# Attention phase: reworked reuse of the residual buffer, the normalisation statistics and the head outputs across batches

A Trainium2 kernel in raw Bass, reviewed for correctness before it was run.

## The reference

~~~python
import numpy as np
import jax
import jax.numpy as jnp
def _softmax(x, axis=-1):
    return jax.nn.softmax(x, axis=axis)
def _gelu(x):
    return jax.nn.gelu(x, approximate=True)
def _silu(x):
    return jax.nn.silu(x)
def _sigmoid(x):
    return jax.nn.sigmoid(x)
def _layernorm(x, axis=-1, eps=1e-05):
    m = jnp.mean(x, axis=axis, keepdims=True)
    v = jnp.var(x, axis=axis, keepdims=True)
    return (x - m) / jnp.sqrt(v + eps)
def _scatter_add(tgt, idx, src, axis=0):
    return tgt.at[idx].add(src)
def _segment_sum(src, seg, n):
    return jax.ops.segment_sum(src, seg, n)
kernel_name = 'mk_seq_postln_d1_jaxref_r4_983633'
def setup_inputs(seed: int=0):
    np.random.seed(seed)
    _w = jnp.asarray
    def _L0_attn_setup():
        import jax, jax.numpy as jnp
        import numpy as np
        NUM_HEADS = 16
        def _heads(t, B, L, nh, hd):
            return t.reshape(B, L, nh, hd).transpose(0, 2, 1, 3)
        def _attention(q, k, v, bias):
            hd = q.shape[-1]
            scores = jnp.einsum('bhqd,bhkd->bhqk', q, k) / jnp.sqrt(jnp.float32(hd))
            if bias is not None:
                scores = scores + bias[None, None]
            attn = jax.nn.softmax(scores, axis=-1)
            return jnp.einsum('bhqk,bhkd->bhqd', attn, v)
        key = jax.random.key(seed)
        ks = jax.random.split(key, 5)
        B, L, H = (4, 256, 256)
        s = 0.02
        return {'x': jax.random.normal(ks[0], (B, L, H), jnp.float32), 'Wq': jax.random.normal(ks[1], (H, H), jnp.float32) * s, 'Wkv_short': jax.random.normal(ks[2], (H, 2 * H), jnp.float32) * s, 'Wkv_long': jax.random.normal(ks[3], (H, 2 * H), jnp.float32) * s, 'Wo': jax.random.normal(ks[4], (H, H), jnp.float32) * s, 'mix_weight': jnp.float32(0.5), 'decay_factor': jnp.float32(0.95)}
    _L0_attn_in = _L0_attn_setup()
    def _L0_ffn_setup():
        import jax, jax.numpy as jnp
        import numpy as np
        from jax import lax
        T, B, I, M, O = (64, 64, 256, 256, 256)
        def _xavier(key, shape):
            fan_out, fan_in = shape
            limit = float(np.sqrt(6.0 / (fan_in + fan_out)))
            return jax.random.uniform(key, shape, jnp.float32, -limit, limit)
        key = jax.random.key(seed)
        ks = jax.random.split(key, 9)
        x = jax.random.normal(ks[0], (T, B, I), jnp.float32)
        return {'x': x, 'wf': _xavier(ks[1], (M, I)), 'uf': _xavier(ks[2], (M, M)), 'bf': jnp.zeros((M,), jnp.float32), 'wi': _xavier(ks[3], (M, I)), 'ui': _xavier(ks[4], (M, M)), 'bi': jnp.zeros((M,), jnp.float32), 'wc': _xavier(ks[5], (M, I)), 'uc': _xavier(ks[6], (M, M)), 'bc': jnp.zeros((M,), jnp.float32), 'wo': _xavier(ks[7], (O, I)), 'uo': _xavier(ks[8], (O, M)), 'bo': jnp.zeros((O,), jnp.float32), 'in_c': jnp.zeros((M,), jnp.float32)}
    _L0_ffn_in = _L0_ffn_setup()
    _d = {'L0_attn_x': _L0_attn_in['x'], 'L0_attn_Wq': _L0_attn_in['Wq'], 'L0_attn_Wkv_short': _L0_attn_in['Wkv_short'], 'L0_attn_Wkv_long': _L0_attn_in['Wkv_long'], 'L0_attn_Wo': _L0_attn_in['Wo'], 'L0_attn_mix_weight': _L0_attn_in['mix_weight'], 'L0_attn_decay_factor': _L0_attn_in['decay_factor'], 'L0_ffn_wf': _L0_ffn_in['wf'], 'L0_ffn_uf': _L0_ffn_in['uf'], 'L0_ffn_bf': _L0_ffn_in['bf'], 'L0_ffn_wi': _L0_ffn_in['wi'], 'L0_ffn_ui': _L0_ffn_in['ui'], 'L0_ffn_bi': _L0_ffn_in['bi'], 'L0_ffn_wc': _L0_ffn_in['wc'], 'L0_ffn_uc': _L0_ffn_in['uc'], 'L0_ffn_bc': _L0_ffn_in['bc'], 'L0_ffn_wo': _L0_ffn_in['wo'], 'L0_ffn_uo': _L0_ffn_in['uo'], 'L0_ffn_bo': _L0_ffn_in['bo'], 'L0_ffn_in_c': _L0_ffn_in['in_c']}
    _x0 = _d['L0_attn_x']
    _d['L0_attn_x'] = jax.random.normal(jax.random.fold_in(jax.random.key(seed), 1), (16, 512, 256), dtype=_x0.dtype)
    del _x0
    return _d
def reference(L0_attn_x, L0_attn_Wq, L0_attn_Wkv_short, L0_attn_Wkv_long, L0_attn_Wo, L0_attn_mix_weight, L0_attn_decay_factor, L0_ffn_wf, L0_ffn_uf, L0_ffn_bf, L0_ffn_wi, L0_ffn_ui, L0_ffn_bi, L0_ffn_wc, L0_ffn_uc, L0_ffn_bc, L0_ffn_wo, L0_ffn_uo, L0_ffn_bo, L0_ffn_in_c):
    def _L0_attn_ref(x, Wq, Wkv_short, Wkv_long, Wo, mix_weight, decay_factor):
        import jax, jax.numpy as jnp
        import numpy as np
        NUM_HEADS = 16
        def _heads(t, B, L, nh, hd):
            return t.reshape(B, L, nh, hd).transpose(0, 2, 1, 3)
        def _attention(q, k, v, bias):
            hd = q.shape[-1]
            scores = jnp.einsum('bhqd,bhkd->bhqk', q, k) / jnp.sqrt(jnp.float32(hd))
            if bias is not None:
                scores = scores + bias[None, None]
            attn = jax.nn.softmax(scores, axis=-1)
            return jnp.einsum('bhqk,bhkd->bhqd', attn, v)
        B, L, H = x.shape
        nh = NUM_HEADS
        hd = H // nh
        q = _heads(x @ Wq, B, L, nh, hd)
        kv_s = x @ Wkv_short
        k_s = _heads(kv_s[..., :H], B, L, nh, hd)
        v_s = _heads(kv_s[..., H:], B, L, nh, hd)
        pos = jnp.arange(L, dtype=jnp.float32)
        decay_bias = -jnp.abs(pos[None, :] - pos[:, None]) * (1.0 - decay_factor)
        out_short = _attention(q, k_s, v_s, decay_bias)
        kv_l = x @ Wkv_long
        k_l = _heads(kv_l[..., :H], B, L, nh, hd)
        v_l = _heads(kv_l[..., H:], B, L, nh, hd)
        out_long = _attention(q, k_l, v_l, None)
        alpha = jax.nn.sigmoid(mix_weight)
        out = alpha * out_short + (1.0 - alpha) * out_long
        out = out.transpose(0, 2, 1, 3).reshape(B, L, H)
        return out @ Wo
    def _L0_ffn_ref(x, wf, uf, bf, wi, ui, bi, wc, uc, bc, wo, uo, bo, in_c):
        import jax, jax.numpy as jnp
        import numpy as np
        from jax import lax
        T, B, I, M, O = (64, 64, 256, 256, 256)
        def _xavier(key, shape):
            fan_out, fan_in = shape
            limit = float(np.sqrt(6.0 / (fan_in + fan_out)))
            return jax.random.uniform(key, shape, jnp.float32, -limit, limit)
        batch = x.shape[1]
        c0 = jnp.broadcast_to(in_c, (batch, in_c.shape[0]))
        def step(c, xt):
            ft = jax.nn.sigmoid(xt @ wf.T + c @ uf.T + bf)
            it = jax.nn.sigmoid(xt @ wi.T + c @ ui.T + bi)
            gt = jnp.tanh(xt @ wc.T + c @ uc.T + bc)
            c = ft * c + it * gt
            return (c, None)
        c_final, _ = lax.scan(step, c0, x)
        h = jnp.tanh(jnp.einsum('tbi,oi->tbo', x, wo) + c_final @ uo.T + bo)
        return h
    x = L0_attn_x
    x = _layernorm(x + _L0_attn_ref(x, L0_attn_Wq, L0_attn_Wkv_short, L0_attn_Wkv_long, L0_attn_Wo, L0_attn_mix_weight, L0_attn_decay_factor), axis=-1)
    x = _layernorm(x + _L0_ffn_ref(x, L0_ffn_wf, L0_ffn_uf, L0_ffn_bf, L0_ffn_wi, L0_ffn_ui, L0_ffn_bi, L0_ffn_wc, L0_ffn_uc, L0_ffn_bc, L0_ffn_wo, L0_ffn_uo, L0_ffn_bo, L0_ffn_in_c), axis=-1)
    return x
_drawn_inputs = setup_inputs
def setup_inputs(seed=0):
    import zlib
    import numpy as np
    out = dict(_drawn_inputs(seed))
    spreads = {'L0_ffn_bf': (0.0, 0.731),
     'L0_ffn_bi': (0.0, 0.691),
     'L0_ffn_bc': (0.0, 0.1),
     'L0_ffn_bo': (0.0, 0.1),
     'L0_ffn_in_c': (0.0, 0.8)}
    factors = {'L0_attn_Wq': 8.0, 'L0_attn_Wkv_short': 7.28, 'L0_attn_Wkv_long': 8.0, 'L0_attn_Wo': 7.071}
    for name, (base, spread) in spreads.items():
        noise = np.random.default_rng([zlib.crc32(name.encode()), seed]).standard_normal(out[name].shape)
        drawn = base * np.exp(spread * noise) if base else spread * noise
        out[name] = jnp.asarray(drawn.astype(out[name].dtype))
    for name, factor in factors.items():
        out[name] = (out[name] * factor).astype(out[name].dtype)
    return out
~~~

## The kernel before

This version passed the check below.

Parts that the change does not touch are left out, as marked.

~~~python
import concourse.bass as bass
from concourse import mybir
from concourse.alu_op_type import AluOpType as ALU
from contextlib import ExitStack
F32 = mybir.dt.float32
F32R = mybir.dt.float32r
ACT = mybir.ActivationFunctionType
B, L, H = 16, 512, 256
P = 128
NH = 16
HD = H // NH
TC = L // P
KC = H // P
GH = 4
UNITS = 2 * NH // GH
SLOTS = UNITS * TC
RING = 4
AHEAD = 8
SCALE = 0.25
EPS = 1e-5
BIAS_ROW = 3 * HD
ZERO_ROW = BIAS_ROW + 4 * TC
MAX_ROW = ZERO_ROW + 1
ROWS = MAX_ROW + 2
VW = HD + 1
VHALF = 8 * VW + HD - 1
TASKS = {0: ("v", 2, 0), 3: ("v", 3, 0), 4: ("ot", 0, -1), 7: ("ot", 1, -1), 8: ("xt", 0, 1), 11: ("xt", 1, 1),
         12: ("kq", 0, 1), 15: ("kq", 1, 1), 16: ("kq", 2, 1), 19: ("wo", 0, -1), 20: ("wo", 1, -1),
         23: ("v", 0, 1), 24: ("v", 1, 1), 27: ("kq", 3, 1), 28: ("kq", 4, 1), 31: ("kq", 5, 1),
         2: ("pvt", UNITS - 1, -1)}
TASKS |= {4 * u + 6: ("pvt", u, 0) for u in range(UNITS - 1)}
TASKS |= {4 * u - 3: ("shift", u, 0) for u in range(1, UNITS)} | {SLOTS - 3: ("shift", 0, 1)}
COUNT = {"v": 4, "ot": 2, "wo": 2, "xt": 2, "kq": 6, "pvt": UNITS, "shift": UNITS}
def exists(b):
    return not isinstance(b, int) or 0 <= b < B
def wait(eng, sem, b, per, k):
    value = b * per + k
    if isinstance(value, int) and value <= 0:
        return
    eng.wait_ge(sem, value)
def bodies(eng, body):
    body(-1)
    body(0)
    with eng.Fori(1, B - 1) as b:
        body(b)
    body(B - 1)
    body(B)
def unit_of(b, u):
    return (b, u) if u < UNITS else (b + 1, u - UNITS)
def attention_phase(nc, x, x1, Wq, Wks, Wkl, Wo, mix, decay, ident, absdiff, qrows, krows, kab):
    ctx = ExitStack()
    with ctx:
        sb = lambda n, s, d=F32: ctx.enter_context(nc.sbuf_tensor(n, s, d))
        pb = lambda n, s: ctx.enter_context(nc.psum_tensor(n, s, F32))
        sem = lambda n: ctx.enter_context(nc.semaphore(n))
        w_hi, w_lo = sb("w_hi", [P, 4, KC, H], F32R), sb("w_lo", [P, 4, KC, H], F32R)
        wv_hi, wv_lo = sb("wv_hi", [P, KC, 2, 2, P], F32R), sb("wv_lo", [P, KC, 2, 2, P], F32R)
        x_in = sb("x_in", [P, TC, H])
        x_res = sb("x_res", [P, TC, H])
        xt_h, xt_l = sb("xt_h", [P, KC, L], F32R), sb("xt_l", [P, KC, L], F32R)
        kq_h, kq_l = sb("kq_h", [P, 3, 2, L], F32R), sb("kq_l", [P, 3, 2, L], F32R)
        k_op = [sb(f"k_op{i}", [ROWS, GH, L], F32R) for i in range(RING)]
        q_op = [sb(f"q_op{i}", [ROWS, GH, L], F32R) for i in range(RING)]
        vals = sb("vals", [P, TC, 2, 2, VHALF])
        probs = sb("probs", [P, 2, GH, L])
        maxes = sb("maxes", [P, 2, TC, GH])
        shift_row = sb("shift_row", [GH, 2, L], F32R)
        pv_sb = sb("pv_sb", [P, 2, L])
        rden, rdena = sb("rden", [P, 2, TC, GH]), sb("rdena", [P, 2, TC, GH])
        o_att = [sb(f"o_att{a}", [P, TC, NH, HD]) for a in range(2)]
        o_sum = sb("o_sum", [P, TC, H])
        ot_h, ot_l = sb("ot_h", [P, KC, L], F32R), sb("ot_l", [P, KC, L], F32R)
        res = sb("res", [P, TC, H])
        stats, mv = sb("stats", [P, TC, 6]), sb("mv", [P, TC, 2])
        veps, rstd, nmr = (sb(n, [P, TC]) for n in ("veps", "rstd", "nmr"))
        consts = sb("consts", [P, 3, TC])
        id_sb, id_r = sb("id_sb", [P, P]), sb("id_r", [P, P], F32R)
        dist = sb("dist", [P, P])
        dist_h, dist_l = sb("dist_h", [P, P], F32R), sb("dist_l", [P, P], F32R)
        small = sb("small", [P, 8])
        kab_sb = sb("kab_sb", [ROWS - BIAS_ROW, 4])
        NR = ROWS - BIAS_ROW
        stage = probs[:, :, :, :].rearrange("p a h n -> p (a h n)")
        st_q = stage[:, 0:512].rearrange("p (k n) -> p k n", k=KC)
        st_kv = [stage[:, 512 + 1024 * a:1536 + 1024 * a].rearrange("p (k n) -> p k n", k=KC) for a in range(2)]
        st_o = stage[:, 2560:3072].rearrange("p (k n) -> p k n", k=KC)
        rows_in = o_sum[:, :, :].rearrange("p t n -> p (t n)")
        rows_tmp = res[:, :, :].rearrange("p t n -> p (t n)")
        rows_out = ot_h[:, :, :].rearrange("p k n -> p (k n)")
        rows_h = ot_l[:, :, :].rearrange("p k n -> p (k n)")
        b_ps = [pb(f"b_ps{i}", [P, 2, L]) for i in range(2)]
        a_ps = [pb(f"a_ps{i}", [P, L]) for i in range(2)]
        pv_ps = pb("pv_ps", [P, L])
        work = pb("work", [P, L])
        const_in, rows_set, setup, ones_set, exp_mix = map(sem, ("const_in", "rows_set", "setup", "ones_set", "exp_mix"))
        x_loaded, res_loaded, x1_stored = map(sem, ("x_loaded", "res_loaded", "x1_stored"))
        k_loaded = [sem(f"k_loaded{i}") for i in range(RING)]
        q_loaded = [sem(f"q_loaded{i}") for i in range(RING)]
        shift_loaded = [sem(f"shift_loaded{i}") for i in range(2)]
        full = {n: sem(f"{n}_full") for n in COUNT}
        b_full, a_full, pv_full = map(sem, ("b_full", "a_full", "pv_full"))
        a_reduced, exp_done, pv_copied = map(sem, ("a_reduced", "exp_done", "pv_copied"))
        xt_hi, kq_hi, ot_hi = map(sem, ("xt_hi", "kq_hi", "ot_hi"))
        rden_done, rdena_done, osum_done, bn_done, mv_done = map(sem, ("rden_done", "rdena_done", "osum_done", "bn_done", "mv_done"))
        ln_step, normed = map(sem, ("ln_step", "normed"))
        done = {n: sem(f"{n}_done") for n in COUNT}
        N_SETUP = 30
        block = ctx.enter_context(nc.Block())
        @block.sync
        def _(sp):
            copy_words = lambda dst, src: sp.dma_start(dst.bitcast(F32), src.bitcast(F32))
            for dst, src in ((st_q, Wq.rearrange("(k p) n -> p k n", p=P)), (st_kv[0], Wkl.rearrange("(k p) n -> p k n", p=P)),
                             (st_kv[1], Wks.rearrange("(k p) n -> p k n", p=P)), (st_o, Wo.rearrange("(k p) n -> p k n", p=P)),
                             (id_sb[:, :], ident), (dist[:, :], absdiff),
                             (rows_in[0:NR, 0:L], krows), (rows_tmp[0:NR, 0:2 * L], qrows), (kab_sb[:, :], kab),
                             (small[:, 0:1], mix.unsqueeze(0).to_broadcast([P, 1])), (small[:, 1:2], decay.unsqueeze(0).to_broadcast([P, 1]))):
                sp.dma_start(dst, src).then_inc(const_in, 16)
            sp.wait_ge(setup, N_SETUP)
            for h in range(GH):
                for i in range(RING):
                    copy_words(q_op[i][BIAS_ROW:MAX_ROW, h, :], rows_h[0:NR - 2, 0:L]).then_inc(rows_set, 16)
                for i in range(RING):
                    copy_words(k_op[i][BIAS_ROW:ROWS, h, :], rows_out[0:NR, (1 - i % 2) * L:(2 - i % 2) * L]).then_inc(rows_set, 16)
            def load_rows(dst, h, part, half, pos, order, s):
                at = pos + HD * h
                for r, src in enumerate(order):
                    copy_words(dst[HD * r:HD * r + HD, h, :], src[at:at + HD, part, half, :]).then_inc(s, 16)
            def projected(b, n):
                if isinstance(b, int):
                    wait(sp, done["kq"], b, 6, n)
            def load_k(b, u, h):
                if exists(b):
                    g, att = u // 2, u % 2
                    if h == 0:
                        projected(b, 3 * (g // 2) + 2 * att + 1)
                        wait(sp, b_full, b, 2 * SLOTS, 8 * (u - RING + 1))
                    load_rows(k_op[u % RING], h, 2 * att, g // 2, 64 * (g % 2), (kq_h, kq_l, kq_h), k_loaded[u % RING])
            def load_q(b, g, h):
                if exists(b):
                    if h == 0:
                        projected(b, 3 * (g // 2) + 2)
                        wait(sp, b_full, b, 2 * SLOTS, 2 * (8 * g - 14))
                    load_rows(q_op[g], h, 1, g // 2, 64 * (g % 2), (kq_h, kq_h, kq_l), q_loaded[g])
            def body(b):
                for s in range(SLOTS):
                    if s % 4 == 0:
                        for h in range(GH):
                            load_k(*unit_of(b, s // 4 + 3), h)
                    if s % 8 == 2:
                        bb, u = unit_of(b, (s + 14) // 4)
                        for h in range(GH):
                            load_q(bb, u // 2, h)
                    if s in TASKS and TASKS[s][0] == "shift":
                        _, u, off = TASKS[s]
                        bb = b + off
                        if exists(bb):
                            wait(sp, done["shift"], bb, UNITS, u + 1)
                            for h in range(GH):
                                copy_words(q_op[u // 2][MAX_ROW + u % 2:MAX_ROW + u % 2 + 1, h, :],
                                           shift_row[h:h + 1, u % 2, :]).then_inc(shift_loaded[u % 2], 16)
            bodies(sp, body)
        @block.gpsimd
        def _(pool):
            for n, value in ((0, EPS), (1, -0.5), (2, -1.0)):
                pool.memset(consts[:, n, :], value).then_inc(ln_step, 1)
            pool.wait_ge(ln_step, 3)
            def body(b):
                bb = b - 1
                if exists(bb):
                    wait(pool, done["pvt"], bb, UNITS, UNITS)
                    pool.tensor_tensor(o_sum[:, :, :], o_att[0][:, :, :, :].rearrange("p t h d -> p t (h d)"),
                                       o_att[1][:, :, :, :].rearrange("p t h d -> p t (h d)"), ALU.add).then_inc(osum_done, 1)
                    wait(pool, mv_done, bb, TC, TC)
                    pool.tensor_tensor(veps[:, :], mv[:, :, 1], consts[:, 0, :], ALU.add).then_inc(ln_step, 1)
                    wait(pool, ln_step, bb, 4, 3 + 1)
                    pool.tensor_tensor(rstd[:, :], veps[:, :], consts[:, 1, :], ALU.pow).then_inc(ln_step, 1)
                    pool.tensor_tensor(nmr[:, :], mv[:, :, 0], consts[:, 2, :], ALU.mult).then_inc(ln_step, 1)
                    wait(pool, ln_step, bb, 4, 3 + 3)
                    pool.tensor_tensor(nmr[:, :], nmr[:, :], rstd[:, :], ALU.mult).then_inc(ln_step, 1)
            bodies(pool, body)
        @block.scalar
        def _(act):
            act.wait_ge(const_in, 11 * 16)
            act.activation(small[:, 2:3], small[:, 0:1], ACT.Exp, scale=-1.0).then_inc(exp_mix, 1)
            def exp_pair(b, s, hp):
                wait(act, b_full, b, 2 * SLOTS, 2 * s + hp + 1)
                wait(act, pv_full, b, SLOTS, s - 1)
                act.activation(probs[:, s % 2, 2 * hp:2 * hp + 2, :], b_ps[hp][:, :, :], ACT.Exp).then_inc(exp_done, 1)
            def body(b):
                for s in range(SLOTS):
                    if s == 1 and exists(b + 1):
                        act.dma_start(x_in[:, :, :], x[b + 1].rearrange("(t p) n -> p t n", p=P)).then_inc(x_loaded, 16)
                    if s == 21 and exists(b):
                        wait(act, done["wo"], b, 2, 0)
                        act.dma_start(x_res[:, :, :], x[b].rearrange("(t p) n -> p t n", p=P)).then_inc(res_loaded, 16)
                    if s == 25 and exists(b - 1):
                        wait(act, ln_step, b - 1, 4, 3 + 4)
                        for t in range(TC):
                            act.activation(res[:, t, :], res[:, t, :], ACT.Identity, bias=nmr[:, t:t + 1],
                                           scale=rstd[:, t:t + 1]).then_inc(normed, 1)
                        wait(act, normed, b - 1, TC, TC)
                        act.dma_start(x1[b - 1].rearrange("(t p) n -> p t n", p=P), res[:, :, :]).then_inc(x1_stored, 16)
                    if exists(b):
                        exp_pair(b, s, 0)
                        exp_pair(b, s, 1)
                    if s not in TASKS or not exists(b + TASKS[s][2]):
                        continue
                    kind, n, off = TASKS[s]
                    bb = b + off
                    if kind in ("xt", "kq", "ot"):
                        dst, ready, scale = {"xt": (xt_h[:, n % 2, :], xt_hi, 1.0), "ot": (ot_h[:, n % 2, :], ot_hi, 1.0),
                                             "kq": (kq_h[:, n % 3, n // 3, :], kq_hi, SCALE if n % 3 == 1 else 1.0)}[kind]
                        wait(act, full[kind], bb, COUNT[kind], n + 1)
                        act.activation(dst, work[:, :], ACT.Copy, scale=scale).then_inc(ready, 1)
                    if kind == "v":
                        wait(act, full["v"], bb, 4, n + 1)
                        if n == 2:
                            wait(act, pv_full, bb, SLOTS, 0)
                        for j in range(2):
                            src = work[:, 256 * j:256 * j + 256].rearrange("p (a h d) -> p a h d", a=2, d=HD)
                            dst = vals[:, 2 * (n % 2) + j, n // 2, :, 0:8 * VW].rearrange("p a (h e) -> p a h e", e=VW)[:, :, :, 0:HD]
                            act.activation(dst, src, ACT.Copy).then_inc(done["v"], 1)
            bodies(act, body)
            act.wait_ge(x1_stored, 16 * B)
        @block.vector
        def _(dve):
            step = [0]
            def chain(instruction):
                step[0] += 1
                instruction.then_inc(setup, 1)
                dve.wait_ge(setup, step[0])
            def split(hi, lo, value, factor=1.0):
                chain(dve.tensor_scalar(hi, value, factor, None, ALU.mult))
                chain(dve.scalar_tensor_tensor(lo, value, factor, hi.bitcast(F32), ALU.mult, ALU.subtract))
            dve.memset(vals[:, :, :, :, :], 1.0).then_inc(ones_set, 1)
            dve.wait_ge(const_in, 11 * 16)
            split(w_hi[:, 0, :, :], w_lo[:, 0, :, :], st_q)
            for a in range(2):
                split(w_hi[:, 1 + a, :, :], w_lo[:, 1 + a, :, :], st_kv[a][:, :, 0:H])
                for k in range(KC):
                    split(wv_hi[:, k, :, a, :], wv_lo[:, k, :, a, :], st_kv[a][:, k, H:2 * H].rearrange("p (f n) -> p f n", f=2))
            split(w_hi[:, 3, :, :], w_lo[:, 3, :, :], st_o)
            dve.wait_ge(exp_mix, 1)
            chain(dve.tensor_scalar(small[:, 3:4], small[:, 2:3], 1.0, None, ALU.add))
            chain(dve.reciprocal(small[:, 5:6], small[:, 3:4]))
            chain(dve.tensor_scalar(small[:, 4:5], small[:, 5:6], -1.0, 1.0, ALU.mult, ALU.add))
            chain(dve.tensor_scalar(small[:, 6:7], small[:, 1:2], -1.0, 1.0, ALU.mult, ALU.add))
            chain(dve.tensor_scalar(dist[:, :], dist[:, :], small[:, 6:7], -1.0, ALU.mult, ALU.mult))
            split(dist_h[:, :], dist_l[:, :], dist[:, :])
            chain(dve.tensor_scalar(kab_sb[:, 3:4], kab_sb[:, 0:1], small[0:NR, 6:7], kab_sb[:, 1:2], ALU.mult, ALU.add))
            chain(dve.tensor_scalar(rows_in[0:NR, L:2 * L], rows_in[0:NR, 0:L], kab_sb[:, 3:4], None, ALU.mult))
            chain(dve.tensor_copy(id_r[:, :], id_sb[:, :]))
            chain(dve.tensor_copy(rows_h[0:NR, L:2 * L], rows_in[0:NR, L:2 * L]))
            chain(dve.scalar_tensor_tensor(rows_out[0:NR, 0:L], rows_h[0:NR, L:2 * L].bitcast(F32), kab_sb[:, 2:3],
                                           rows_in[0:NR, L:2 * L], ALU.mult, ALU.add))
            chain(dve.tensor_copy(rows_out[0:NR, L:2 * L], rows_tmp[0:NR, L:2 * L]))
            chain(dve.tensor_copy(rows_h[0:NR, 0:L], rows_tmp[0:NR, 0:L]))
            assert step[0] == N_SETUP, step[0]
            def rest(dst, hi, sem_hi, kind, bb, n, scale):
                wait(dve, sem_hi, bb, COUNT[kind], n + 1)
                dve.scalar_tensor_tensor(dst, work[:, :], scale, hi.bitcast(F32), ALU.mult, ALU.subtract).then_inc(done[kind], 1)
            def body(b):
                for s in range(SLOTS):
                    if s == 22 and exists(b - 1):
                        wait(dve, bn_done, b - 1, TC, TC)
                        wait(dve, normed, b - 1, TC, 0)
                    bb, u = unit_of(b, (s + AHEAD) // 4)
                    def reduce(h, bb=bb, u=u, s=s):
                        if exists(bb):
                            wait(dve, a_full, bb, 16 * UNITS, 16 * u + 4 * (s % 4) + h + 1)
                            dve.reduce_max(maxes[:, u % 2, s % 4, h:h + 1], a_ps[h % 2][:, :],
                                           mybir.AxisListType.X).then_inc(a_reduced, 1)
                    by_scalar = s in TASKS and TASKS[s][0] in ("xt", "kq", "ot")
                    for h in range(3 if by_scalar else 2):
                        reduce(h)
                    if s in TASKS and exists(b + TASKS[s][2]):
                        kind, n, off = TASKS[s]
                        bb = b + off
                        if kind == "xt":
                            rest(xt_l[:, n, :], xt_h[:, n, :], xt_hi, kind, bb, n, 1.0)
                        if kind == "kq":
                            rest(kq_l[:, n % 3, n // 3, :], kq_h[:, n % 3, n // 3, :], kq_hi, kind, bb, n, SCALE if n % 3 == 1 else 1.0)
                        if kind == "ot":
                            rest(ot_l[:, n, :], ot_h[:, n, :], ot_hi, kind, bb, n, 1.0)
                        if kind == "shift":
                            wait(dve, full["shift"], bb, UNITS, n + 1)
                            wait(dve, shift_loaded[n % 2], bb, 64 * UNITS // 2, 64 * (n // 2))
                            dve.tensor_scalar(shift_row[:, n % 2, :], work[0:GH, :], -1.0, None, ALU.mult).then_inc(done["shift"], 1)
                        if kind == "pvt":
                            g, att = n // 2, n % 2
                            o = work[:, :].rearrange("p (t h e) -> p t h e", t=TC, h=GH)
                            wait(dve, full["pvt"], bb, UNITS, n + 1)
                            dve.reciprocal(rden[:, att, :, :], o[:, :, :, HD]).then_inc(rden_done, 1)
                            wait(dve, rden_done, bb, UNITS, n + 1)
                            dve.tensor_scalar(rdena[:, att, :, :], rden[:, att, :, :], small[:, 4 + att:5 + att], None,
                                              ALU.mult).then_inc(rdena_done, 1)
                            wait(dve, rdena_done, bb, UNITS, n + 1)
                            wait(dve, osum_done, bb, 1, 0)
                            dve.tensor_tensor(o_att[att][:, :, GH * g:GH * g + GH, :], o[:, :, :, 0:HD],
                                              rdena[:, att, :, :].unsqueeze(3).to_broadcast([P, TC, GH, HD]),
                                              ALU.mult).then_inc(done["pvt"], 1)
                        if kind == "wo":
                            wait(dve, full["wo"], bb, 2, n + 1)
                            wait(dve, res_loaded, bb, 16, 16)
                            wait(dve, x1_stored, bb, 16, 0)
                            r = res[:, 2 * n:2 * n + 2, :]
                            dve.tensor_tensor(r, work[:, :].rearrange("p (t n) -> p t n", t=2), x_res[:, 2 * n:2 * n + 2, :],
                                              ALU.add).then_inc(done["wo"], 1)
                            wait(dve, done["wo"], bb, 2, n + 1)
                            for j in range(2):
                                dve.bn_stats(stats[:, 2 * n + j, :], res[:, 2 * n + j, :]).then_inc(bn_done, 1)
                    for h in range(3 if by_scalar else 2, GH):
                        reduce(h)
                    if s == 22 and exists(b - 1):
                        for t in range(TC):
                            dve.bn_aggr(mv[:, t, :], stats[:, t, :]).then_inc(mv_done, 1)
                    if s % 4 == 0:
                        bb, u = (b, s // 4 - 1) if s else (b - 1, UNITS - 1)
                        if exists(bb):
                            wait(dve, pv_full, bb, SLOTS, 4 * u + 4)
                            dve.tensor_copy(pv_sb[:, u % 2, :], pv_ps[:, :]).then_inc(pv_copied, 1)
            bodies(dve, body)
        @block.tensor
        def _(pe):
            pe.wait_ge(ones_set, 1)
            pe.wait_ge(setup, N_SETUP)
            pe.wait_ge(rows_set, 16 * GH * 2 * RING)
            def three(out, lhs, rhs):
                last = None
                pairs = [(k, a, c) for k in range(KC) for a, c in ((0, 0), (1, 0), (0, 1))]
                for i, (k, a, c) in enumerate(pairs):
                    last = pe.matmul(out, lhs(a, k), rhs(c, k), start=(i == 0), stop=(i == len(pairs) - 1))
                return last
            def score(out, lhs, rhs, chunk, rows, diagonals):
                last = pe.matmul(out, lhs[0:rows, P * chunk:P * chunk + P], rhs[0:rows, :], start=True, stop=not diagonals)
                for i, d in enumerate(diagonals):
                    last = pe.matmul(out[:, P * chunk:P * chunk + P], id_r[:, :], d[:, :], start=False, stop=(i == len(diagonals) - 1))
                return last
            def score_pair(b, s, hp):
                u, c = s // 4, s % 4
                q, k = q_op[u // 2], k_op[u % RING]
                if c == 0 and hp == 0:
                    wait(pe, shift_loaded[u % 2], b, 64 * UNITS // 2, 64 * (u // 2 + 1))
                wait(pe, exp_done, b, 2 * SLOTS, 2 * s + hp - 1)
                for j in range(2):
                    h = 2 * hp + j
                    last = score(b_ps[hp][:, j, :], k[:, h, :], q[:, h, :], c, ROWS - 1 + u % 2, (dist_h, dist_l) if u % 2 else ())
                last.then_inc(b_full, 1)
            def score_for_max(b, s, h):
                bb, u = unit_of(b, (s + AHEAD) // 4)
                c = s % 4
                if not exists(bb):
                    return
                q, k = q_op[u // 2], k_op[u % RING]
                if c == 0 and h == 0:
                    wait(pe, k_loaded[u % RING], bb, 384, 192 * (u // RING + 1))
                    wait(pe, q_loaded[u // 2], bb, 192, 192)
                wait(pe, a_reduced, bb, 16 * UNITS, 16 * u + 4 * c + h - 1)
                score(a_ps[h % 2][:, :], q[:, h, :], k[:, h, :], c, MAX_ROW, (dist_h,) if u % 2 else ()).then_inc(a_full, 1)
            def weigh(b, s):
                u, c = s // 4, s % 4
                g, att = u // 2, u % 2
                wait(pe, exp_done, b, 2 * SLOTS, 2 * s + 2)
                if c == 0:
                    wait(pe, pv_copied, b, UNITS, u)
                    if u in (0, UNITS // 2):
                        wait(pe, done["v"], b, 8, 4 if u == 0 else 8)
                for h in range(GH):
                    at = VW * (GH * (g % 2) + h)
                    last = pe.matmul(pv_ps[32 * h:32 * h + 32, :], vals[:, c, g // 2, att, at:at + 32], probs[:, s % 2, h, :],
                                     start=(c == 0), stop=(c == TC - 1))
                last.then_inc(pv_full, 1)
            def work_task(b, s):
                kind, n, off = TASKS[s]
                bb = b + off
                if not exists(bb):
                    return
                for back in range(1, SLOTS + 1):
                    at, ob = (s - back, b) if s >= back else (s - back + SLOTS, b - 1)
                    if isinstance(ob, int) and ob < -1:
                        break
                    if at in TASKS and exists(ob + TASKS[at][2]):
                        k0, n0, off0 = TASKS[at]
                        per, m = (8, 2 * n0 + 2) if k0 == "v" else (COUNT[k0], n0 + 1)
                        wait(pe, done[k0], ob + off0, per, m)
                        break
                if kind == "xt":
                    wait(pe, x_loaded, bb, 16, 16)
                    for t in range(TC):
                        last = pe.transpose(work[:, P * t:P * t + P], x_in[:, t, P * n:P * n + P], id_sb[:, :])
                if kind == "kq":
                    w, half = (1, 0, 2)[n % 3], n // 3
                    wait(pe, done["xt"], bb, 2, 2)
                    last = three(work[:, :], lambda a, k: (w_hi, w_lo)[a][:, w, k, P * half:P * half + P],
                                 lambda a, k: (xt_h, xt_l)[a][:, k, :])
                if kind == "v":
                    wait(pe, done["xt"], bb, 2, 2)
                    for j in range(2):
                        t = 2 * (n % 2) + j
                        last = three(work[:, 256 * j:256 * j + 256], lambda a, k: (xt_h, xt_l)[a][:, k, P * t:P * t + P],
                                     lambda a, k: (wv_hi, wv_lo)[a][:, k, n // 2, :, :])
                if kind == "ot":
                    wait(pe, osum_done, bb, 1, 1)
                    for t in range(TC):
                        last = pe.transpose(work[:, P * t:P * t + P], o_sum[:, t, P * n:P * n + P], id_sb[:, :])
                if kind == "wo":
                    wait(pe, done["ot"], bb, 2, 2)
                    for j in range(2):
                        t = 2 * n + j
                        last = three(work[:, 256 * j:256 * j + 256], lambda a, k: (ot_h, ot_l)[a][:, k, P * t:P * t + P],
                                     lambda a, k: (w_hi, w_lo)[a][:, 3, k, :])
                if kind == "pvt":
                    wait(pe, pv_copied, bb, UNITS, n + 1)
                    for t in range(TC):
                        last = pe.transpose(work[:, P * t:P * t + P], pv_sb[:, n % 2, P * t:P * t + P], id_sb[:, :])
                if kind == "shift":
                    wait(pe, a_reduced, bb, 16 * UNITS, 16 * n + 16)
                    for t in range(TC):
                        last = pe.transpose(work[0:GH, P * t:P * t + P], maxes[:, n % 2, t, :], id_sb[:, :])
                last.then_inc(full[kind], 1)
            def body(b):
                for s in range(SLOTS):
                    if exists(b):
                        score_pair(b, s, 0)
                    score_for_max(b, s, 0)
                    if exists(b):
                        score_pair(b, s, 1)
                    score_for_max(b, s, 1)
                    if s in TASKS:
                        work_task(b, s)
                    score_for_max(b, s, 2)
                    bb, ss = (b, s - 1) if s else (b - 1, SLOTS - 1)
                    if exists(bb):
                        weigh(bb, ss)
                    score_for_max(b, s, 3)
            bodies(pe, body)
GATES = 3
def recurrence_phase(nc, x1, wx, uc, gate_bias, wo, uo, bo, in_c, ident, out):
    T = B
    ctx = ExitStack()
    with ctx:
        sb = lambda n, s, d=F32: ctx.enter_context(nc.sbuf_tensor(n, s, d))
        pb = lambda n, s: ctx.enter_context(nc.psum_tensor(n, s, F32))
        sem = lambda n: ctx.enter_context(nc.semaphore(n))
        wx_h, wx_l = sb("wx_h", [P, GATES, KC, H], F32R), sb("wx_l", [P, GATES, KC, H], F32R)
        uc_h, uc_l = sb("uc_h", [P, GATES, KC, H], F32R), sb("uc_l", [P, GATES, KC, H], F32R)
        wo_h, wo_l = sb("wo_h", [P, 2, KC, H], F32R), sb("wo_l", [P, 2, KC, H], F32R)
        hpre = sb("hpre", [P, T, TC, H])
        x_step = sb("x_step", [P, TC, H])
        xt_h, xt_l = sb("xs_h", [P, KC, L], F32R), sb("xs_l", [P, KC, L], F32R)
        act_out = sb("act_out", [P, KC, GATES, L])
        state, keep, gain = sb("state", [P, KC, L]), sb("keep", [P, KC, L]), sb("gain", [P, KC, L])
        s_h, s_l = sb("s_h", [P, KC, L], F32R), sb("s_l", [P, KC, L], F32R)
        bias_in, bias = sb("bias_in", [P, GATES, KC]), sb("bias", [P, GATES, KC])
        c_in = sb("c_in", [P, KC])
# ... lines 456 to 469 left out
        hp_full, hp_done, gate_full, gate_done, kept, gained, s_done, s_hi, s_lo = map(sem, (
            "hp_full", "hp_done", "gate_full", "gate_done", "kept", "gained", "s_done", "s_hi_done", "s_lo_done"))
        co_full, co_done, back_in, pre_done, tanh_done, sum_done, bn_done, mv_done, ln_step, normed, stored = map(sem, (
            "co_full", "co_done", "back_in", "pre_done", "tanh_done", "sum_done", "bn2_done", "mv2_done", "ln2_step", "normed2", "stored"))
        in_back = [sem(f"in_back{i}") for i in range(2)]
        out_sem = [sem(f"out_stored{i}") for i in range(2)]
        N_SETUP = 14
# ... lines 477 to 492 left out
        @block.gpsimd
        def _(pool):
            for n, value in ((0, EPS), (1, -0.5), (2, -1.0)):
                pool.memset(consts[:, n, :], value).then_inc(ln_step, 1)
            pool.wait_ge(ln_step, 3)
            pool.wait_ge(co_done, 3)
            pool.wait_ge(hp_done, 2 * T)
            def add_state(t):
                pool.tensor_tensor(hpre[:, t, :, :], hpre[:, t, :, :], c_out[:, :, :], ALU.add).then_inc(pre_done, 1)
            def scales(t2, i):
                base = t2 * 8 + 4 * i + 3
                if not isinstance(t2, int) or t2 + i > 0:
                    pool.wait_ge(normed, t2 * (2 * TC) + TC * i)
                pool.wait_ge(mv_done, t2 * (2 * TC) + TC * (i + 1))
                pool.tensor_tensor(veps[:, i, :], mv[:, i, :, 1], consts[:, 0, :], ALU.add).then_inc(ln_step, 1)
                pool.wait_ge(ln_step, base + 1)
                pool.tensor_tensor(rstd[:, i, :], veps[:, i, :], consts[:, 1, :], ALU.pow).then_inc(ln_step, 1)
                pool.tensor_tensor(nmr[:, i, :], mv[:, i, :, 0], consts[:, 2, :], ALU.mult).then_inc(ln_step, 1)
                pool.wait_ge(ln_step, base + 3)
                pool.tensor_tensor(nmr[:, i, :], nmr[:, i, :], rstd[:, i, :], ALU.mult).then_inc(ln_step, 1)
            add_state(0)
            add_state(1)
            for i in range(2):
                add_state(2 + i)
                scales(0, i)
            with pool.Fori(1, T // 2 - 1) as t2:
                for i in range(2):
                    add_state(t2 * 2 + 2 + i)
# ... lines 521 to 524 left out
        def _(act):
# ... lines 526 to 566 left out
            def normalise(t2, i):
                act.wait_ge(ln_step, t2 * 8 + 4 * i + 3 + 4)
                for c in range(TC):
                    act.activation(summed[:, i, c, :], summed[:, i, c, :], ACT.Identity, bias=nmr[:, i, c:c + 1],
                                   scale=rstd[:, i, c:c + 1]).then_inc(normed, 1)
                act.wait_ge(normed, t2 * (2 * TC) + TC * (i + 1))
                act.dma_start(tokens(out[t2 * 2 + i]), summed[:, i, :, :]).then_inc(out_sem[i], 16)
            def back(t2, i):
# ... lines 575 to 724 left out
def build(nc, x, Wq, Wkv_short, Wkv_long, Wo, mix, decay, wx, uc, gate_bias, wo, uo, bo, in_c,
          ident, absdiff, qrows, krows, kab, out):
    x1 = nc.dram_tensor("x1_dram", [B, L, H], F32, kind="Internal").ap()
# ... lines 728 to 750 left out
def kernel(**inputs):
# ... lines 752 to 766 left out
    args = [nc.dram_tensor(k, v.shape, mybir.dt.from_np(v.dtype), kind="ExternalInput").ap() for k, v in arrays.items()]
    out = nc.dram_tensor("out", (B, L, H), F32, kind="ExternalOutput").ap()
# ... lines 769 to 772 left out
~~~

## The change

The change trims waits on the Vector engine in the attention phase and gives the x1 store semaphore an initial credit. GpSimd raises `x1_stored` by 16 with a one-element memset of `res`, so the residual add of every batch, the first included, waits for a uniform `16 * bb + 16`. The `normed` wait before `bn_aggr` is dropped because the residual add already waits for the previous batch's store. The `osum_done` wait is kept only for the first unit of each attention kind, since later units follow on the same in-order queue.

~~~diff
--- before.py
+++ after.py
@@ -163,8 +163,9 @@
         def _(pool):
             for n, value in ((0, EPS), (1, -0.5), (2, -1.0)):
                 pool.memset(consts[:, n, :], value).then_inc(ln_step, 1)
             pool.wait_ge(ln_step, 3)
+            pool.memset(res[0:1, 0, 0:1], 0.0).then_inc(x1_stored, 16)
             def body(b):
                 bb = b - 1
                 if exists(bb):
                     wait(pool, done["pvt"], bb, UNITS, UNITS)
@@ -262,9 +263,8 @@
             def body(b):
                 for s in range(SLOTS):
                     if s == 22 and exists(b - 1):
                         wait(dve, bn_done, b - 1, TC, TC)
-                        wait(dve, normed, b - 1, TC, 0)
                     bb, u = unit_of(b, (s + AHEAD) // 4)
                     def reduce(h, bb=bb, u=u, s=s):
                         if exists(bb):
                             wait(dve, a_full, bb, 16 * UNITS, 16 * u + 4 * (s % 4) + h + 1)
@@ -294,16 +294,17 @@
                             wait(dve, rden_done, bb, UNITS, n + 1)
                             dve.tensor_scalar(rdena[:, att, :, :], rden[:, att, :, :], small[:, 4 + att:5 + att], None,
                                               ALU.mult).then_inc(rdena_done, 1)
                             wait(dve, rdena_done, bb, UNITS, n + 1)
-                            wait(dve, osum_done, bb, 1, 0)
+                            if n < 2:
+                                wait(dve, osum_done, bb, 1, 0)
                             dve.tensor_tensor(o_att[att][:, :, GH * g:GH * g + GH, :], o[:, :, :, 0:HD],
                                               rdena[:, att, :, :].unsqueeze(3).to_broadcast([P, TC, GH, HD]),
                                               ALU.mult).then_inc(done["pvt"], 1)
                         if kind == "wo":
                             wait(dve, full["wo"], bb, 2, n + 1)
                             wait(dve, res_loaded, bb, 16, 16)
-                            wait(dve, x1_stored, bb, 16, 0)
+                            wait(dve, x1_stored, bb, 16, 16)
                             r = res[:, 2 * n:2 * n + 2, :]
                             dve.tensor_tensor(r, work[:, :].rearrange("p (t n) -> p t n", t=2), x_res[:, 2 * n:2 * n + 2, :],
                                               ALU.add).then_inc(done["wo"], 1)
                             wait(dve, done["wo"], bb, 2, n + 1)
~~~

## The check

The check is the build for the chip, then a run in the instruction-level simulator with its race detector on. The run must end, and the outputs must be finite and agree with the reference within bounds. The ways it can end:

A. it passes
B. a data race: two accesses to the same memory (SBUF, PSUM or DRAM) that nothing orders, a PSUM bank conflict among them
C. a semaphore race: a wait that different increments can meet, or an increment or clear that is not ordered with a wait and can change what the wait sees
D. deadlock or hang: instructions wait on each other for ever, whether the build finds the cycle, the simulator stops, or the run times out
E. NaN or inf turns up in an output or on the way
F. wrong values: finite, but they differ from the reference by more than the check allows
G. a read of memory that was never written or still holds another tile's data, or an access out of bounds
H. the build refuses the kernel: no space, an operand or instruction that the hardware rules do not allow, or a check of the builder such as low-precision accumulation
I. the chip stops the program with an error

## The review, before the run

**1. `res` during setup (least trusted).** The new line is `pool.memset(res[0:1, 0, 0:1], 0.0).then_inc(x1_stored, 16)`. It writes partition 0, element 0 of `res` at kernel start. Its only predecessor is `pool.wait_ge(ln_step, 3)`, which covers GpSimd's own three memsets of `consts`.

At that moment `res` is setup staging: `rows_tmp = res[:, :, :].rearrange("p t n -> p (t n)")`.
- The sync engine loads `(rows_tmp[0:NR, 0:2 * L], qrows)`. With BIAS_ROW = 48, ZERO_ROW = 64, MAX_ROW = 65 and ROWS = 67, NR is 19. The DMA writes partitions 0 to 18, elements 0 to 1023, which includes the memset's word.
- The Vector engine then reads that word in `dve.tensor_copy(rows_h[0:NR, 0:L], rows_tmp[0:NR, 0:L])`.

GpSimd waits on neither `const_in` nor `setup`. The sync engine issues the load without waiting on anything. The Vector engine waits for `const_in` at 176 but for nothing from GpSimd during setup. The memset is therefore unordered against the DMA write and against the Vector read. If it lands between them, `qrows[0, 0]` becomes zero in the bias rows. Whatever the timing, no semaphore connects the two writers. The first Vector wait on `x1_stored` is in the `wo` task of batch 0, long after setup.

**2. Last x1 store.** `x1_stored` now totals 16 + 16·16 = 272, but the scalar engine still ends with `act.wait_ge(x1_stored, 16 * B)`, that is 256. The memset and stores 0 to 14 already make 256, and the `wo` task of batch 15 has waited for exactly that. The store of `x1[15]` can thus be in flight when the phase ends, with the recurrence phase reading `x1` next. An engine barrier alone would not prove that the DMA has landed. This may be a second hazard, much later than the first.

**3. `x1_stored` in the steady state.** `wait(dve, x1_stored, bb, 16, 16)` asks for the memset plus stores 0 to bb−1. Store bb comes after `wo` of bb through `bn_done`, `mv_done`, `ln_step` and `normed`, so stores are serial. Neither a later store nor partial DMA increments can meet an earlier wait. Batch 0 needs 16, which only the memset can supply. There is no deadlock. A compute increment of 16 on a DMA semaphore is unusual; it leaves a small chance of a build refusal.

**4. Dropped `normed` wait.** `bn_aggr` for b−1 overwrites `mv`, which GpSimd read for b−2. In the same body, slots 19 and 20 run `wo` for b−1, which waits for store b−2. That store was issued after `wait(act, normed, b - 1, TC, TC)` in the previous body, and those activations waited for all four `ln_step` increments. The order holds transitively, so this removal is safe.

**5. `osum_done` only for n < 2.** Units 0 to 6 run on the Vector queue at slots 6, 10, … 30, and unit 7 at slot 2 of the next body. Unit 0's wait blocks the queue, so units 2 to 7 inherit it. `o_att[0]` and `o_att[1]` are both covered. Safe.

**6. Shapes and numerics.** The memset is a legal one-element fp32 SBUF write. In steady state the residual add overwrites it before any use. PSUM banks, score operands and softmax arithmetic are untouched.

The earliest failure should be the setup conflict on `res[0, 0, 0]`.

A 5%, B 83%, C 5%, D 1%, E 0.5%, F 2%, G 0.5%, H 2.5%, I 0.5%.

Forecast: B.

## The result

The version failed with a data race.

~~~text
RaceCondition: Single-core race (core 0)
WRITE(res) without proper synchronization with prior op WRITE(res) which is Pool instruction #8, but this WRITE is only synchronized with Pool instructions through #4. The current op is SDMA packets on HWDGE queue of SP (qSPDynamicHW) engines 0 (#7 on engine 0).
Prior Instruction I-763 :  PL Memset out=[dt.float32@res_set:[[1024, 1], [1, 1]]] mode=Const constant=0  update:S[x1_stored]+=16
Current Instruction I-59 :  SP DMACopy out=[dt.float32@res_set:[[1024, 19], [1, 1024]]] in=[dt.float32@in_qrows_set:[[1024, 19], [1, 1024]]] queue=qSPDynamicHW mode=Copy oob_is_err=True cce_op=AluOpType.bypass single_packet=False ant_dge_precooked=True  update:S[const_in]+=16
~~~

## The repair

A later version passed the same check. Against the failing version:

~~~diff
--- before.py
+++ after.py
@@ -158,19 +158,19 @@
                             for h in range(GH):
                                 copy_words(q_op[u // 2][MAX_ROW + u % 2:MAX_ROW + u % 2 + 1, h, :],
                                            shift_row[h:h + 1, u % 2, :]).then_inc(shift_loaded[u % 2], 16)
             bodies(sp, body)
         @block.gpsimd
         def _(pool):
             for n, value in ((0, EPS), (1, -0.5), (2, -1.0)):
                 pool.memset(consts[:, n, :], value).then_inc(ln_step, 1)
             pool.wait_ge(ln_step, 3)
-            pool.memset(res[0:1, 0, 0:1], 0.0).then_inc(x1_stored, 16)
+            pool.memset(nmr[:, :], 0.0).then_inc(x1_stored, 16)
             def body(b):
                 bb = b - 1
                 if exists(bb):
                     wait(pool, done["pvt"], bb, UNITS, UNITS)
                     pool.tensor_tensor(o_sum[:, :, :], o_att[0][:, :, :, :].rearrange("p t h d -> p t (h d)"),
                                        o_att[1][:, :, :, :].rearrange("p t h d -> p t (h d)"), ALU.add).then_inc(osum_done, 1)
                     wait(pool, mv_done, bb, TC, TC)
                     pool.tensor_tensor(veps[:, :], mv[:, :, 1], consts[:, 0, :], ALU.add).then_inc(ln_step, 1)
                     wait(pool, ln_step, bb, 4, 3 + 1)
~~~

## Why

The fault is the added line `pool.memset(res[0:1, 0, 0:1], 0.0).then_inc(x1_stored, 16)`. It was placed where `res` had not yet become the residual buffer. During setup the same memory is staging under another name: `rows_tmp = res[:, :, :].rearrange("p t n -> p (t n)")`. The sync engine loads `qrows` into `rows_tmp[0:NR, 0:2 * L]`.

The sizes match the message. `BIAS_ROW` is 48, `ZERO_ROW` is 64, `ROWS` is 67, so `NR` is 19. A row of `res` holds TC · H = 1024 elements, and 2 · L is 1024. The DMA's output `[[1024, 19], [1, 1024]]` therefore covers partitions 0 to 18 in full. The memset's output `[[1024, 1], [1, 1]]` is element 0 of partition 0, inside that area.

Nothing orders the two writes. The sync engine issues its eleven loads before its first wait, `sp.wait_ge(setup, N_SETUP)`. GpSimd has waited only on its own `ln_step`, not on `const_in`. The memset's increment of `x1_stored` has its first waiter on the Vector engine, in the `wo` task. In the simulated run the memset came first and the load second. The load was ordered only after Pool instruction #4, and the memset is #8, so the detector stopped the run.

The message names the two writes only. By the code, the Vector read `dve.tensor_copy(rows_h[0:NR, 0:L], rows_tmp[0:NR, 0:L])` is just as unordered with the memset. No run reported that pair.

The repair changes one line: the target becomes `nmr[:, :]`. No setup line shown uses `nmr`. Its next write is GpSimd's own `nmr` product for batch 0, after `wait(pool, mv_done, bb, TC, TC)`. That `mv_done` comes from the Vector engine after the `wo` tasks of batch 0, and these waited for `x1_stored` at 16, which only the memset can have supplied. ScalarE reads `nmr` only after `ln_step`. The new memset is thus ordered before every later use, and the conflicting write to staging is gone. This cures the reported race and does not merely silence the check. The memset only carries the increment, and its value is never needed.

The other edits stand unchanged in the passing version, so they did not cause this failure:
- the uniform `wait(dve, x1_stored, bb, 16, 16)`;
- the removed `normed` wait;
- the `osum_done` wait under `if n < 2`;
- the increment of 16 from a compute instruction.

One matter stays open. `act.wait_ge(x1_stored, 16 * B)` still asks for 256, while the credit and sixteen stores now total 272. The wait no longer proves that the last store has landed. The repaired version passed with this line as it is. Whether something in the lines left out orders that store is not shown. Raising the wait to `16 * B + 16` would restore the old meaning (not run). The evidence also does not say which instruction Pool #4 is.

## On a chip

It could do harm only if `qrows[0, 0]` was not 0 already (the lines that fill `qrows` are left out, so this is not shown): if the memset lands after the `qrows` load and before the Vector copy, the memset's 0 stands in the row copied into every `q_op`, while in the simulated order the load simply overwrites the zero. That rests on the code and on the Trainium skill, "Trainium Architecture — The Big Picture", which says that engines run independently and that unsynchronised access to the same memory is a real hazard. The roughly 2 µs fixed cost of a DMA in the skill's "DMA: Bandwidth & Descriptors" does not settle which order is the likelier one, and no chip run is shown. The same page asks that a DMA's semaphore be dedicated to it and be 0 at its first DMA use. The credit on `x1_stored` departs from that in the repaired version too, which only the simulator has been shown to accept.

## The review in hindsight

The review was right in letter, place and pair of accesses. The deciding step was to ask what `res` is at kernel start rather than what its name says. It quoted the `rows_tmp` alias, computed `NR` as 19 to show that the DMA covers the memset's word, and then found no wait on `const_in` or `setup` ahead of the memset on GpSimd. The message's two access patterns confirm that arithmetic.

Its clearing of the dropped `normed` wait and of the `osum_done` condition agrees with the repaired version, which keeps both and passes.

Its possible second hazard, the final `act.wait_ge(x1_stored, 16 * B)`, has correct counts: 256 asked against 272 supplied. The repaired version passed with that line unchanged, so the check did not object to it. The review did say that this hazard would come much later than the first, and it did not rest the forecast on it.

## What to carry to other kernels

When an instruction is added only to raise a semaphore, treat its dummy write as a real write, and look up every alias of its target at the moment it runs. A buffer that looks idle in the steady state may be DMA staging during setup. Pick a target that the same engine writes, and check that no other instruction touches it until after the semaphore has been waited on. Before crediting a semaphore that a DMA raises, check what the DMA page asks, that it be 0 at its first DMA use; the repaired version here departs from that and passes in the simulator. After giving a semaphore an initial credit, recount every wait on it, the final one included.
